# A change to a kernel

A Trainium2 kernel in raw Bass. Each change is traced through the code before it is run; then its result is given, and at the end why.

## The inputs

The reference program's inputs, by name, type and shape:

~~~text
x: float32 [8, 512, 2048]
itok_B_3_7: int32 [8]
L0_cond_weight: float32 [8, 2048, 2048]
L0_ffn_W_res: float32 [16, 2048]
L0_ffn_W_pre: float32 [4, 2048]
L0_ffn_W_post: float32 [4, 2048]
L0_ffn_H_res_base: float32 [4, 4]
L0_ffn_H_pre_base: float32 [4]
L0_ffn_H_post_base: float32 [4]
L0_ffn_gate: float32 [1]
L0_ffn_W_branch: float32 [512, 512]
~~~

## The kernel

This version passes the check below. Parts that the changes do not touch are left out, as marked.

~~~python
from contextlib import ExitStack
import numpy as np
import concourse.bass as bass
from concourse import mybir
F32 = mybir.dt.float32
F32R = mybir.dt.float32r
I32 = mybir.dt.int32
ACT = mybir.ActivationFunctionType
ALU = mybir.AluOpType
AX = mybir.AxisListType.X
P = 128
BATCHES, TOKENS, DIM = 8, 512, 2048
ADAPTERS = 8
STREAMS = 4
C = DIM // STREAMS
TILES = TOKENS // P
CHUNKS = DIM // P
UNIT_CHUNKS = 2
PASS_UNITS = CHUNKS // UNIT_CHUNKS
UNITS = STREAMS * PASS_UNITS
LO_SLOTS = 4
HI_SLOTS = 4
AHEAD = 2
NRES = STREAMS * STREAMS
NLOGIT = NRES + 2 * STREAMS
GATE = NLOGIT
MIX_PAIRS = TILES * 2
OUT_SLOTS = 4
RMS_EPS = 1.1920929e-07
TAU = 0.1
# ... lines 31 to 44 stand in the diff
GATHER_AT = 5
X_AT = {28: (0,), 29: (1,), 30: (2,), 31: (3,), 32: (4,), 33: (5,), 34: (6, 7)}
RMS_AT = 0
# ... lines 48 to 71 left out
    for U, count in table.items():
# ... lines 73 to 78 left out
ASKS, DONES = 9, 10
GROUPS, GROUP = 4, P // 4
END_PLANES = TILES * GROUPS
ROWMAX, LOG, SUM, COLMAX, A, B, INV = range(7)
def build(nc, xt, xn, wt, ids, wall, base, wb, kept, out):
    ctx = ExitStack()
    with ctx:
# ... lines 86 to 89 left out
        def sem(name):
            return ctx.enter_context(nc.semaphore(name))
        def raw_and_low(name, shape):
            place = nc.sbuf_base
# ... lines 94 to 97 left out
        grouped = nc.alloc_sbuf_tensor_at("grouped", [P, GROUPS, TILES, C], F32,
# ... lines 99 to 103 left out
        cond = sb("cond", [P, 2, STREAMS, TILES, C])
        piece = sb("piece", [P, OUT_SLOTS, 2, C])
# ... lines 106 to 114 left out
        ident = sb("ident", [P, P])
        pair_sum = sb("pair_sum", [2 * NLOGIT, NLOGIT])
        base_sb = sb("base_sb", [P, NLOGIT + 1])
        logit = sb("logit", [P, TILES, NLOGIT])
# ... lines 119 to 128 left out
        late_own = nc.alloc_sbuf_tensor_at("late_own", [P, LATE_OWN, 2, C], F32,
# ... lines 130 to 133 left out
        spread_kern = nc.alloc_sbuf_tensor_at("spread_kern", [
            P, GROUPS, TILES * STREAMS, STREAMS], F32, offset=end_kern)
        own_kern = nc.alloc_sbuf_tensor_at("own_kern", [P, GROUPS, TILES * STREAMS], F32,
                                           offset=end_kern + GROUPS * TILES * NRES * 4)
        end_minus = end_kern + GROUPS * TILES * (NRES + STREAMS) * 4
        minus_ident = nc.alloc_sbuf_tensor_at("minus_ident", [P, P], F32R, offset=end_minus)
# ... lines 140 to 152 stand in the diff
        late_x = w_raw[:, 0:2, :, :].rearrange("p s k c -> p (s k) c")
        assert len(late_out) == LATE_SLOTS
        assert CHUNKS == END_PLANES and LO_SLOTS == OUT_SLOTS == TILES == STREAMS
        acc = [ps(f"acc{t}", [P, C]) for t in range(TILES)]
# ... lines 157 to 163 stand in the diff
        base_in, wall_in, wb_in = sem("base_in"), sem("wall_in"), sem("wb_in")
        const_hi, const_ready = sem("const_hi"), sem("const_ready")
# ... lines 166 to 180 left out
        act_ask, act_done = sem("act_ask"), sem("act_done")
        gate_exp, gate_ready = sem("gate_exp"), sem("gate_ready")
# ... lines 183 to 189 stand in the diff
        cond_grouped = sem("cond_grouped")
        matrix_ready, kern_spread = sem("matrix_ready"), sem("kern_spread")
        mix_block_ready, block_mixed = sem("mix_block_ready"), sem("block_mixed")
        out_ready = sem("out_ready")
        late_turned, late_hi_ready = sem("late_turned"), sem("late_hi_ready")
        late_taken, late_lo_ready = sem("late_taken"), sem("late_lo_ready")
        late_post_ready = sem("late_post_ready")
# ... lines 197 to 203 stand in the diff
        mixed = sem("mixed")
        y_spread = sem("y_spread")
# ... lines 206 to 209 left out
        def wait_unit(eng, b, unit):
            n, u = divmod(unit, PASS_UNITS)
            if isinstance(b, int) and b * UNITS + unit < 0:
                return
            if u < PASS_UNITS - 1:
                eng.wait_ge(unit_done, (b * STREAMS + n) * (PASS_UNITS - 1) + u + 1)
            else:
                eng.wait_ge(acc_done, (b * STREAMS + n + 1) * TILES)
# ... lines 218 to 227 left out
        def _(sp):
            def index(value):
                return value if isinstance(value, int) else sp.snap(value)
            def adapter_of(b):
                return sp.value_load(ids[0:1, bass.ds(b, 1)], min_val=0, max_val=ADAPTERS - 1)
            def load_weights(adapter, b, unit):
                slot = unit % LO_SLOTS
                place = index(adapter * UNITS + unit % UNITS)
                wait_unit(sp, b, unit - LO_SLOTS)
                sp.dma_start(w_raw[:, slot, :, :],
                             wt[bass.ds(place, 1), :, :]
                             .rearrange("a p (k c) -> (a p) k c", k=UNIT_CHUNKS)
                             ).then_inc(w_in[slot], 16)
            def load_x(b, u):
                place = index(b * PASS_UNITS + u)
                wait_unit(sp, b - 1, 3 * PASS_UNITS + u)
                sp.dma_start(x_raw[:, 2 * u:2 * u + 2, :],
# ... lines 245 to 250 stand in the diff
                for g in range(GROUPS):
                    sp.dma_start(grouped[j * GROUP:(j + 1) * GROUP, g, :, :],
                                 cond[g * GROUP:(g + 1) * GROUP, 1, j, :, :]
# ... lines 254 to 274 stand in the diff
                last = isinstance(b, int) and b == BATCHES - 1
                if not end:
                    for k in range(UNIT_CHUNKS):
                        sp.dma_start(x_raw[:, k, :], xt[0, :, k * TOKENS:(k + 1) * TOKENS]
                                     ).then_inc((x_first_in, x_in[0])[k], 16)
                    adapter = adapter_of(b)
                    for k in range(UNIT_CHUNKS):
                        sp.dma_start(w_raw[:, 0, k, :],
                                     wt[bass.ds(index(adapter * UNITS), 1), :,
# ... lines 284 to 292 left out
                for U in range(UNITS):
# ... lines 294 to 296 left out
                    if not end and U == CONSTANTS_IN:
                        sp.dma_start(wall_raw, wall).then_inc(wall_in, 16)
                        sp.dma_start(wb_raw, wb).then_inc(wb_in, 16)
                        sp.dma_start(base_sb[:], base.to_broadcast([P, NLOGIT + 1])
                                     ).then_inc(base_in, 16)
                    if not last:
                        if unit == UNITS - 1:
                            following = adapter_of(b + 1)
                        if unit >= UNITS:
# ... lines 306 to 311 stand in the diff
                                     ).then_inc(late_kept, 16)
            batches(sp, body, ending)
            for slot in range(OUT_SLOTS):
                sp.wait_ge(stored[slot], (BATCHES - 1) * 2 * 16)
            for slot in range(LATE_SLOTS):
                sp.wait_ge(late_added[slot], len(range(slot, LATES * MIX_PAIRS, LATE_SLOTS)) * 16)
            sp.wait_ge(stored_last, (MIX_PAIRS + 1) * 16)
        @block.gpsimd
        def _(pool):
            nc.gpsimd.memset(ident[:], 0.0).then_inc(ident_zero, 1)
# ... lines 322 to 325 left out
            def add_residual(c, q):
                place, slot = c * MIX_PAIRS + q, q % OUT_SLOTS
                residual = xn[bass.ds(place, 1), :, :].rearrange("a p (s c) -> (a p) s c", s=2)
                pool.wait_ge(y_spread, (place + 1) * 2)
                nc.gpsimd.dma_start(piece[:, slot, :, :], residual, accum_op=ALU.add
                                    ).then_inc(residual_in[slot], 16)
            def store(c, q):
                pool.wait_ge(mixed, 1 + c * MIX_PAIRS + q + 1)
                nc.gpsimd.dma_start(out[bass.ds(c * MIX_PAIRS + q, 1), :, :]
# ... lines 335 to 337 left out
            def add_late(r):
                late, q = divmod(r, MIX_PAIRS)
                place, slot = (BATCHES - 2 - late) * MIX_PAIRS + q, r % LATE_SLOTS
                pool.wait_ge(late_spread, (r + 1) * 2)
                pool.wait_ge(stored[q % OUT_SLOTS], (place // OUT_SLOTS + 1) * 16)
                nc.gpsimd.dma_start(out[bass.ds(place, 1), :, :]
# ... lines 344 to 358 stand in the diff
                                    xn[(BATCHES - 1) * MIX_PAIRS + q, :, :]
                                    .rearrange("p (e c) -> p e c", e=2),
                                    accum_op=ALU.add).then_inc(end_added[q], 16)
            for b in range(1, BATCHES):
                spread_at = SPREAD_AT_LATE if b - 1 >= FIRST_LATE else SPREAD_AT
                for U in range(UNITS):
                    for q in range(MIX_PAIRS):
                        if b > 1 and stores_at(b - 2)[q] + 1 == U + UNITS:
                            store(b - 2, q)
                        if stores_at(b - 1)[q] + 1 == U:
                            store(b - 1, q)
# ... lines 370 to 394 stand in the diff
            def w_high(b, unit):
                act.wait_ge(w_in[unit % LO_SLOTS],
                            (b * (UNITS // LO_SLOTS) + unit // LO_SLOTS + 1) * 16)
                wait_unit(act, b, unit - HI_SLOTS)
                nc.scalar.activation(w_hi[:, unit % HI_SLOTS, :, :],
                                     w_raw[:, unit % LO_SLOTS, :, :], ACT.Copy
                                     ).then_inc(w_hi_ready, 1)
            def x_high(b, u):
                act.wait_ge(x_in[u], (b + 1) * 16)
# ... lines 404 to 406 left out
            def first_high():
                for k in range(UNIT_CHUNKS):
                    act.wait_ge((x_first_in, x_in[0])[k], 16)
# ... lines 410 to 414 left out
            def evacuate(b, parity, n, t):
# ... lines 416 to 419 left out
                if n == 0 and not (isinstance(b, int) and b < 2):
                    act.wait_ge(mixed, 1 + (b - 1) * MIX_PAIRS)
# ... lines 422 to 431 left out
            def ending():
                b, c = BATCHES, BATCHES - 1
                first_tile, job = FIRST_LATE * TILES, (BATCHES * STREAMS - 1) * TILES
                asks, dones = c * ASKS, c * DONES
                def weigh(o, i, weight, signal):
                    nc.scalar.activation(o, i, ACT.Copy, scale=weight).then_inc(signal, 1)
                def pre_high(t):
                    act.wait_ge(pre_turned, first_tile + t + 1)
                    if t > 0:
                        act.wait_ge(y_ready, first_tile + t)
                    else:
                        act.wait_ge(late_turned, TILES)
                    nc.scalar.activation(end_t[:, 0, :], y_ps[t % 2][:], ACT.Copy
                                         ).then_inc(pre_hi_ready, 1)
                def pre_low(t):
# ... lines 447 to 456 stand in the diff
                              logit[:, t, NRES + STREAMS + i:NRES + STREAMS + i + 1],
                              y_block_ready)
                def copy_y(t):
# ... lines 460 to 480 stand in the diff
                    act.wait_ge(late_post_ready, LATES)
                    for r in range(2 * k, 2 * k + 2):
                        slot = r % LATE_SLOTS
                        if r >= LATE_SLOTS:
# ... lines 485 to 497 stand in the diff
                for k in range(C // P):
                    act.wait_ge(turn_done, job + k + 1)
# ... lines 500 to 503 left out
                    nc.scalar.activation((cond_t, xpre_t)[k % 2][:, 0, :],
                                         (turn_ps, y_ps[0])[k % 2][:], ACT.Copy
                                         ).then_inc(cond_hi_ready, 1)
                    if k == 1:
                        act.wait_ge(cond_ready, job + TILES)
                        nc.scalar.activation(acc[TILES - 1][:], acc[TILES - 1][:], ACT.Square,
                                             accum_out=ssq[:, TILES - 1, STREAMS - 1:STREAMS]
                                             ).then_inc(acc_free, 1)
                        act.wait_ge(ident_ready, 1)
                        nc.scalar.activation(minus_ident[:], ident[:], ACT.Copy, scale=-1.0
# ... lines 514 to 558 stand in the diff
                    act.wait_ge(project_done, job)
                nc.scalar.activation(cond_t[:, 0, :], turn_ps[:], ACT.Copy
# ... lines 561 to 564 left out
            def copy_logits(b, place):
                act.wait_ge(project_done, b * STREAMS * TILES)
                nc.scalar.activation(place[0:2 * NLOGIT, :], logit_ps[0:2 * NLOGIT, :],
                                     ACT.Copy).then_inc(logit_copied, 1)
# ... lines 569 to 576 left out
            def answer_log_step(asks, k):
                ask = asks + (3 if k == 0 else 6)
                if k > 0:
                    answer(ask, vec[:, LOG, :], vec[:, SUM, :], ACT.Ln)
                    ask = ask + 1
                answer(ask, work[:], work[:], ACT.Exp)
                answer(ask + 1, vec[:, LOG, :], vec[:, SUM, :], ACT.Ln)
                answer(ask + 2, work[:], work[:], ACT.Exp)
            def spread_y(c, q):
                slot, (t, p) = q % OUT_SLOTS, divmod(q, 2)
                act.wait_ge(y_ready, c * TILES + t + 1)
                act.wait_ge(stored[slot], (c * MIX_PAIRS + q) // OUT_SLOTS * 16)
# ... lines 589 to 592 left out
            def spread_first_stream(c, side, q):
                slot, (t, p) = q % OUT_SLOTS, divmod(q, 2)
                act.wait_ge(matrix_made, c + 1)
                act.wait_ge(stored[slot], (c * MIX_PAIRS + q) // OUT_SLOTS * 16)
# ... lines 597 to 600 left out
            def body(b, parity, end):
                last = isinstance(b, int) and b == BATCHES - 1
# ... lines 603 to 608 left out
                asks, dones = (b - 1) * ASKS, (b - 1) * DONES
# ... lines 610 to 662 left out
        def _(dve):
# ... lines 664 to 670 left out
            def x_low(b, u):
                dve.wait_ge(x_hi_ready, b * PASS_UNITS + u + 1)
# ... lines 673 to 676 left out
            def constants():
# ... lines 678 to 689 left out
                nc.vector.tensor_reduce(same_stream[:], by_stream, AX, ALU.add
                                        ).then_inc(masks_ready, 1)
                nc.vector.tensor_reduce(same_token[:], ident[:].rearrange(
                    "p (j k) -> p k j", j=STREAMS), AX, ALU.add).then_inc(masks_ready, 1)
                nc.vector.tensor_copy(select[:], by_stream.unsqueeze(2).to_broadcast(
                    [P, GROUPS, STREAMS, GROUP])).then_inc(masks_ready, 1)
# ... lines 696 to 701 left out
                nc.vector.tensor_scalar(gate[:, 2:3], gate[:, 1:2], -1.0, 1.0, ALU.mult,
                                        ALU.add).then_inc(mixed, 1)
# ... lines 704 to 709 left out
            def body(b, parity, end, alone=False):
# ... lines 711 to 718 left out
                def after(number):
                    dve.wait_ge(step, number)
# ... lines 721 to 743 left out
                def mean_square():
                    dve.wait_ge(acc_free, b * STREAMS * TILES)
                    link(reduce(vec[:, 0, 0:TILES], ssq[:], AX, ALU.add))
                    nc.vector.tensor_scalar(vec[:, 0, 0:TILES], vec[:, 0, 0:TILES], 1.0 / DIM,
                                            RMS_EPS, ALU.mult, ALU.add).then_inc(act_ask, 1)
                    asked[1] += 2
                def statistics():
# ... lines 751 to 766 left out
                    tt(heads, heads, head_b, ALU.subtract).then_inc(act_ask, 1)
# ... lines 768 to 775 left out
                def log_step(k):
# ... lines 777 to 786 left out
                    tt(work_r, source, over_rows(ROWMAX), ALU.subtract).then_inc(act_ask, 1)
# ... lines 788 to 853 left out
                def pre_low(t):
                    dve.wait_ge(pre_hi_ready, c * TILES + t + 1)
                    nc.vector.tensor_tensor(xpre_t[:, 1, :], y_ps[t % 2][:],
                                            xpre_t[:, 0, :].bitcast(F32), ALU.subtract
                                            ).then_inc(pre_lo_ready, 1)
                def mix_term(c, side, q, j):
                    (t, p), slot = divmod(q, 2), q % OUT_SLOTS
                    first_term = 1 if c >= FIRST_LATE else 0
                    if j == first_term:
                        dve.wait_ge(residual_in[slot], (c * 2 + q // OUT_SLOTS + 1) * 16)
# ... lines 864 to 876 left out
                def share_ending():
                    for k in range(C // P):
                        job = (BATCHES * STREAMS - 1) * TILES + k
                        parts = (cond_t, xpre_t)[k % 2]
# ... lines 881 to 892 left out
                    dve.wait_ge(masks_ready, 3)
                    link(tt(spread_kern[:], logit_ps[:, 0:GROUPS * TILES * NRES].rearrange(
                        "p (g f j) -> p g f j", g=GROUPS, j=STREAMS),
                            same_stream[:].unsqueeze(1).unsqueeze(1).to_broadcast(
                                [P, GROUPS, TILES * STREAMS, STREAMS]), ALU.mult))
                    link(reduce(own_kern[:], spread_kern[:], AX, ALU.add))
                    def block_of(t):
                        weights = own_kern[:, :, t * STREAMS:(t + 1) * STREAMS]
                        tt(mix_block[:, t, :, :].rearrange("p g (i k) -> p g i k", i=STREAMS),
                           weights.unsqueeze(3).to_broadcast([P, GROUPS, STREAMS, GROUP]),
                           same_token[:].unsqueeze(1).unsqueeze(1).to_broadcast(
# ... lines 904 to 920 stand in the diff
                if first:
                    dve.wait_ge(first_hi_ready, UNIT_CHUNKS)
# ... lines 923 to 928 left out
                for U in range(UNITS):
                    n, u = divmod(U, PASS_UNITS)
# ... lines 931 to 983 left out
        def _(pe):
            def half_unit(b, U, half):
# ... lines 986 to 988 left out
                if n == 0 and not half:
                    pe.wait_ge(x_lo_ready, b * PASS_UNITS + u + 1)
                for t in range(half * TILES // 2, (half + 1) * TILES // 2):
# ... lines 992 to 1002 left out
                    if u == PASS_UNITS - 1:
                        mm.then_inc(acc_done, 1)
                if half and u < PASS_UNITS - 1:
                    mm.then_inc(unit_done, 1)
            def unit_by_product(u):
# ... lines 1008 to 1025 left out
                mm.then_inc(unit_done, 1)
            def turn(source, plane_job, k):
# ... lines 1028 to 1031 left out
                for t in range(TILES):
                    mm = nc.tensor.transpose(turn_ps[:, t * P:(t + 1) * P],
                                             source[:, t, k * P:(k + 1) * P], ident[:])
                mm.then_inc(turn_done, 1)
            def project(n, k, job, parts=cond_t):
                pe.wait_ge(cond_lo_ready, job + 1)
                chunk = n * (C // P) + k
                nc.tensor.matmul(logit_ps[0:2 * NLOGIT, :], wall_sb[:, chunk, :],
                                 parts[:, 0, :], start=(chunk == 0), stop=False,
                                 skip_group_check=True)
                mm = nc.tensor.matmul(logit_ps[0:NLOGIT, :], wall_sb[:, chunk, 0:NLOGIT],
                                      parts[:, 1, :], start=False, stop=(chunk == CHUNKS - 1),
                                      skip_group_check=True)
                mm.then_inc(project_done, 1)
            def gather(b, place):
                pe.wait_ge(logit_copied, b)
                for t in range(TILES):
                    mm = nc.tensor.matmul(turn_ps[:, t * NLOGIT:(t + 1) * NLOGIT],
                                          place[0:2 * NLOGIT, t * P:(t + 1) * P], pair_sum[:],
                                          start=True, stop=True)
                mm.then_inc(logit_gathered, 1)
            def turn_pre(c, t):
# ... lines 1054 to 1056 left out
                for k in range(C // P):
                    cols = slice(k * P, (k + 1) * P)
                    mm = nc.tensor.transpose(y_ps[t % 2][:, cols], xpre[:, 0, cols], ident[:])
                mm.then_inc(pre_turned, 1)
            def branch(c, t, bank):
                pe.wait_ge(pre_lo_ready, c * TILES + t + 1)
                for k in range(C // P):
                    cols = slice(k * P, (k + 1) * P)
                    high, low = xpre_t[:, 0, cols], xpre_t[:, 1, cols]
                    for m, (stationary, half) in enumerate(((high, 0), (high, 1), (low, 0))):
                        mm = nc.tensor.matmul(bank[:], stationary, wb_sb[:, half, k, :],
                                              start=(k == 0 and m == 0),
                                              stop=(k == C // P - 1 and m == 2))
                mm.then_inc(y_ready, 1)
            def ending():
                first_tile, job = FIRST_LATE * TILES, (BATCHES * STREAMS - 1) * TILES
                def turn_last(k):
# ... lines 1074 to 1079 left out
                    for t in range(TILES):
                        if k == 0 and t == TILES - 1:
                            pe.wait_ge(cond_ready, job + TILES)
                        mm = nc.tensor.transpose((turn_ps, y_ps[0])[k % 2][:, t * P:(t + 1) * P],
# ... lines 1084 to 1100 stand in the diff
                    pe.wait_ge(pre_hi_ready, first_tile + t + 1)
                    nc.tensor.matmul(y_ps[t % 2][:], minus_ident[:], end_t[:, 0, :],
                                     start=False, stop=True, skip_group_check=True
                                     ).then_inc(pre_taken, 1)
                def turn_late(k):
                    late, t = divmod(k, TILES)
                    if late == 0:
                        pe.wait_ge(pre_ready, (BATCHES - 2) * TILES + t + 1)
                    else:
                        pe.wait_ge(late_back, 16)
                    if k == 1:
                        pe.wait_ge(logit_copied, BATCHES)
                    if k == 2:
                        pe.wait_ge(stats_read, BATCHES)
                    if k > 2:
                        pe.wait_ge(late_lo_ready, k - 1)
                    for m in range(C // P):
                        cols = slice(m * P, (m + 1) * P)
                        mm = nc.tensor.matmul(late_turn[k][:, cols], (xpre, late_x)[late][:, t, cols],
                                              ident[:], start=(m == 0), stop=(m == C // P - 1),
                                              skip_group_check=True)
                    mm.then_inc(late_turned, 1)
                def take_late(k):
                    pe.wait_ge(minus_ready, 1)
                    pe.wait_ge(late_hi_ready, k + 1)
                    nc.tensor.matmul(late_turn[k][:], minus_ident[:], late_parts[k % 2][:, 0, :],
                                     start=False, stop=True, skip_group_check=True
                                     ).then_inc(late_taken, 1)
                def multiply(parts, bank):
                    for k in range(C // P):
                        cols = slice(k * P, (k + 1) * P)
                        high, low = parts[:, 0, cols], parts[:, 1, cols]
                        for m, (stationary, half) in enumerate(((high, 0), (high, 1), (low, 0))):
                            mm = nc.tensor.matmul(bank[:], stationary, wb_sb[:, half, k, :],
                                                  start=(k == 0 and m == 0),
                                                  stop=(k == C // P - 1 and m == 2))
                    return mm
                def branch_late(k):
# ... lines 1139 to 1160 stand in the diff
                    for g in range(GROUPS):
                        mm = nc.tensor.matmul(logit_ps[:, g * width:(g + 1) * width],
                                              select[:, g, :, :].rearrange("p j k -> p (j k)"),
# ... lines 1164 to 1178 stand in the diff
                        turn_last(k + 1)
                    project(STREAMS - 1, k, job + k, (cond_t, xpre_t)[k % 2])
                turn_late(0)
# ... lines 1182 to 1216 stand in the diff
                    U, half = divmod(H, 2)
                    n = U // PASS_UNITS
                    if end or U >= BY_PRODUCT:
                        half_unit(b, U, half)
                    elif half == 0:
                        unit_by_product(U)
                    if n > 0 or end:
                        job = (b * STREAMS + n - 1) * TILES
                        plane, side = (n - 1, parity) if n > 0 else (STREAMS - 1, 1 - parity)
                        at = H % (2 * PASS_UNITS)
# ... lines 1227 to 1245 left out
def kernel(x, itok_B_3_7, L0_cond_weight, L0_ffn_W_res, L0_ffn_W_pre, L0_ffn_W_post,
# ... lines 1247 to 1254 left out
    xn = x.reshape(BATCHES, TILES, P, 2, 2 * C).transpose(0, 1, 3, 2, 4)
    xn = xn.reshape(BATCHES, MIX_PAIRS, P, 2 * C).copy()
# ... lines 1257 to 1280 left out
    last = got[-1].reshape(TILES, 2, STREAMS, GROUP, 2, C).transpose(0, 1, 4, 3, 2, 5)
# ... lines 1282 to 1285 left out
~~~

## The check

Each version is built for the chip and then run in the instruction-level simulator with its race detector on. The run must end, and the outputs must be finite and agree with the reference within bounds. A version can fail by a data race, a semaphore race, a deadlock, NaN or inf, wrong values, a read of memory that it has not written, or a refusal by the build. The simulator fills memory that was never written with NaN and refuses most reads of bytes that still belong to an earlier tile.

## Change 1, to the kernel above

~~~diff
--- before.py
+++ after.py
@@ -31,14 +31,16 @@
 LATES = 2
 FIRST_LATE = BATCHES - 1 - LATES
 LATE_TILES = LATES * TILES
-LATE_OWN, LATE_SLOTS = 3, 5
+LATE_OWN, LATE_SLOTS = 3, 11
+COPIED = 10
+MIX_ORDER = tuple(range(COPIED, 16)) + tuple(range(COPIED))
+BLOCK_ORDER = (2, 3, 0, 1)
 BLOCKS = 2
 FAST = 24
 FIRST_X = 3
 CONSTANTS_IN, CONSTANTS_AT = 2, 6
 BY_PRODUCT = 2
 WARM_UP = 32
-SUMS_AFTER = 2
 TURN_AT = {True: (0, 1, 2, 3), False: (1, 5, 8, 11)}
 PROJECT_AT = {True: (1, 2, 3, 4), False: (4, 8, 11, 15)}
 SPLIT_AT = {True: (0, 0, 1, 1), False: (1, 3, 4, 6)}
@@ -140,13 +142,16 @@
         assert end_minus + P * 4 <= (
             w_hi_place + HI_SLOTS * UNIT_CHUNKS * C * 4)
         end_out = x_raw
-        end_c, end_term = cond[:, 1, :, :, :], cond[:, 0, :, :, :]
+        end_c = cond[:, 1, :, :, :]
+        pre_diag = cond[:, 0, 0, :, :].rearrange("p t (j m) -> p t j m", j=STREAMS)
         mix_block = w_raw[:, 0:2, :, :].rearrange("p s k c -> p (s k c)").rearrange(
             "p (t g m) -> p t g m", g=GROUPS, m=P)
         y_block = w_raw[:, 2:4, :, :].rearrange("p s k c -> p (s k c)").rearrange(
             "p (t g m) -> p t g m", g=GROUPS, m=P)
         y_sb = piece[:].rearrange("p s e c -> p (s e) c")
         late_out = [late_own[:, i, :, :] for i in range(LATE_OWN)]
+        for j in range(1, STREAMS):
+            late_out += [cond[:, 0, j, 2 * h:2 * h + 2, :] for h in range(2)]
         late_out += [piece[:, i, :, :] for i in range(OUT_SLOTS // 2, OUT_SLOTS)]
         end_t = nc.alloc_sbuf_tensor_at("end_t", [P, 2, C], F32R, offset=xpre_place)
         late_parts = (cond_t, xpre_t)
@@ -157,7 +162,8 @@
         logit_ps = ps("logit_ps", [P, C])
         turn_ps = ps("turn_ps", [P, C])
         y_ps = [ps(f"y_ps{i}", [P, C]) for i in range(2)]
-        end_bank = acc + y_ps
+        end_bank = (turn_ps, acc[3], acc[0], acc[1], acc[2], y_ps[0], y_ps[1], logit_ps)
+        sum_bank = acc[TILES - 1]
         late_turn = [y_ps[1]] + [(turn_ps, logit_ps)[k % 2] for k in range(1, LATE_TILES)]
         w_in = [sem(f"w_in{i}") for i in range(LO_SLOTS)]
         x_in = [sem(f"x_in{i}") for i in range(PASS_UNITS)]
@@ -183,7 +189,7 @@
         pre_ready, pre_turned = sem("pre_ready"), sem("pre_turned")
         pre_hi_ready, pre_lo_ready = sem("pre_hi_ready"), sem("pre_lo_ready")
         y_ready = sem("y_ready")
-        pre_weighed, pre_taken = sem("pre_weighed"), sem("pre_taken")
+        pre_spread, pre_taken = sem("pre_spread"), sem("pre_taken")
         minus_ready, masks_ready = sem("minus_ready"), sem("masks_ready")
         y_copied, y_block_ready = sem("y_copied"), sem("y_block_ready")
         base_summed, base_ready = sem("base_summed"), sem("base_ready")
@@ -197,7 +203,6 @@
         late_y_ready, late_spread = sem("late_y_ready"), sem("late_spread")
         late_added = [sem(f"late_added{i}") for i in range(LATE_SLOTS)]
         matrix_made = sem("matrix_made")
-        pre_summed = [sem(f"pre_summed{i}") for i in range(TILES)]
         late_kept, late_back = sem("late_kept"), sem("late_back")
         end_added = [sem(f"end_added{i}") for i in range(MIX_PAIRS)]
         step = sem("step")
@@ -245,6 +250,10 @@
                              xt[bass.ds(place, 1), :, :]
                              .rearrange("a p (k s) -> (a p) k s", k=UNIT_CHUNKS)
                              ).then_inc(x_in[u], 16)
+            def load_last_residual(q):
+                wait_unit(sp, BATCHES - 1, 3 * PASS_UNITS + q)
+                sp.dma_start(end_out[:, 2 * q:2 * q + 2, :], xn[(BATCHES - 1) * MIX_PAIRS + q, :, :]
+                             .rearrange("p (e c) -> p e c", e=2)).then_inc(x_in[q], 16)
             def group_cond(j):
                 if j == STREAMS - 1:
                     sp.wait_ge(cond_ready, BATCHES * STREAMS * TILES)
@@ -254,21 +263,22 @@
                                  ).then_inc(cond_grouped, 16)
             def store_planes(n, number):
                 q, e = divmod(n, 2)
-                sp.wait_ge(out_ready, n + number)
+                sp.wait_ge(out_ready, MIX_ORDER.index(n) + number)
                 sp.dma_start(out[(BATCHES - 1) * MIX_PAIRS + q, :, e * C:(e + number) * C]
                              .rearrange("p (e c) -> p e c", e=number),
                              end_out[:, n:n + number, :]).then_inc(stored_last, 16)
             def ending():
+                load_last_residual(MIX_PAIRS - 1)
                 sp.wait_ge(acc_done, BATCHES * STREAMS * TILES)
                 sp.wait_ge(late_kept, 16)
                 sp.dma_start(late_x, kept.rearrange("p (t c) -> p t c", t=TILES)
                              ).then_inc(late_back, 16)
                 for j in range(STREAMS):
                     group_cond(j)
-                for q in range(MIX_PAIRS - 1):
-                    store_planes(2 * q, 2)
-                for e in range(2):
-                    store_planes(END_PLANES - 2 + e, 1)
+                for n in MIX_ORDER[0:END_PLANES - 2:2]:
+                    store_planes(n, 2)
+                for n in MIX_ORDER[END_PLANES - 2:]:
+                    store_planes(n, 1)
             def rows(t, place):
                 return t[bass.ds(place, 1), :, :].rearrange("a p (s c) -> (a p) s c", s=2)
             def body(b, parity, end):
@@ -306,6 +316,8 @@
                             load_weights(following, b, unit)
                     if not last and U > 3 * PASS_UNITS:
                         load_x(b + 1, U - 3 * PASS_UNITS - 1)
+                    if last and U - 3 * PASS_UNITS - 1 in range(COPIED // 2, MIX_PAIRS):
+                        load_last_residual(U - 3 * PASS_UNITS - 1)
                     if last and U == 0:
                         sp.wait_ge(pre_ready, (FIRST_LATE + 1) * TILES)
                         sp.dma_start(kept.rearrange("p (t c) -> p t c", t=TILES), xpre[:]
@@ -344,15 +356,6 @@
                                     .rearrange("a p (s c) -> (a p) s c", s=2),
                                     late_out[slot], accum_op=ALU.add
                                     ).then_inc(late_added[slot], 16)
-            def sum_pre(t, j):
-                pool.wait_ge(pre_weighed, (t + 1) * STREAMS)
-                if j > 1:
-                    pool.wait_ge(pre_summed[t], (j - 1) * 16)
-                nc.gpsimd.dma_start(end_term[:, 0, t, :], end_term[:, j, t, :], accum_op=ALU.add
-                                    ).then_inc(pre_summed[t], 16)
-            def add_late_tile(k):
-                add_late(2 * k)
-                add_late(2 * k + 1)
             def add_end(q):
                 pool.wait_ge(base_ready, 2 * q + 2)
                 nc.gpsimd.dma_start(end_out[:, 2 * q:2 * q + 2, :],
@@ -370,25 +373,20 @@
                         if U == spread_at[q]:
                             add_residual(b - 1, q)
             store(BATCHES - 2, MIX_PAIRS - 1)
-            sum_pre(0, 1)
-            sum_pre(1, 1)
-            sum_pre(0, 2)
-            sum_pre(2, 1)
-            sum_pre(1, 2)
-            add_late_tile(0)
-            sum_pre(0, 3)
-            sum_pre(3, 1)
-            sum_pre(2, 2)
-            sum_pre(1, 3)
-            add_late_tile(1)
-            sum_pre(3, 2)
-            sum_pre(2, 3)
-            add_late_tile(2)
-            sum_pre(3, 3)
-            for k in range(3, LATE_TILES):
+            def add_late_tile(k):
+                add_late(2 * k)
+                add_late(2 * k + 1)
+            for k in range(4):
                 add_late_tile(k)
-            for q in range(MIX_PAIRS):
-                add_end(q)
+            add_end(0)
+            add_end(1)
+            add_late_tile(4)
+            add_end(2)
+            add_late_tile(5)
+            add_late_tile(6)
+            add_end(3)
+            add_end(4)
+            add_late_tile(7)
         @block.scalar
         def _(act):
             nc.scalar.preload_act_table_set("natural_log_exp_and_others")
@@ -447,10 +445,10 @@
                     act.wait_ge(pre_taken, t + 1)
                     nc.scalar.activation(end_t[:, 1, :], y_ps[t % 2][:], ACT.Copy
                                          ).then_inc(pre_lo_ready, 1)
-                def weigh_streams(t):
+                def spread_pre(t):
                     for j in range(STREAMS):
-                        weigh(end_term[:, j, t, :], end_c[:, j, t, :],
-                              logit[:, t, NRES + j:NRES + j + 1], pre_weighed)
+                        weigh(pre_diag[:, t, j, :], ident[:],
+                              logit[:, t, NRES + j:NRES + j + 1], pre_spread)
                 def spread_post(t):
                     for i in range(STREAMS):
                         weigh(y_block[:, t, :, i * GROUP:(i + 1) * GROUP], select[:, :, i, :],
@@ -460,21 +458,18 @@
                     act.wait_ge(y_ready, first_tile + t + 1)
                     nc.scalar.activation(y_sb[:, t, :], y_ps[t % 2][:], ACT.Copy
                                          ).then_inc(y_copied, 1)
-                def late_halves(k):
-                    parts = late_parts[k % 2]
+                def late_high(k):
                     act.wait_ge(late_turned, k + 1)
                     if k < 2:
                         act.wait_ge(project_done, job + C // P)
                     else:
                         act.wait_ge(late_y_ready, k - 1)
-                    nc.scalar.activation(parts[:, 0, :], late_turn[k][:], ACT.Copy
+                    nc.scalar.activation(late_parts[k % 2][:, 0, :], late_turn[k][:], ACT.Copy
                                          ).then_inc(late_hi_ready, 1)
+                def late_low(k):
                     act.wait_ge(late_taken, k + 1)
-                    nc.scalar.activation(parts[:, 1, :], late_turn[k][:], ACT.Copy
+                    nc.scalar.activation(late_parts[k % 2][:, 1, :], late_turn[k][:], ACT.Copy
                                          ).then_inc(late_lo_ready, 1)
-                def pre_halves(t):
-                    pre_high(t)
-                    pre_low(t)
                 def spread_late(k):
                     late, t = divmod(k, TILES)
                     act.wait_ge(late_y_ready, k + 1)
@@ -485,13 +480,13 @@
                             act.wait_ge(late_added[slot], r // LATE_SLOTS * 16)
                         for s in range(2):
                             i = 2 * (r % 2) + s
-                            nc.scalar.activation(late_out[slot][:, s, :], acc[k % TILES][:],
+                            nc.scalar.activation(late_out[slot][:, s, :], acc[k % 3][:],
                                                  ACT.Copy, scale=late_post[:, late, t, i:i + 1]
                                                  ).then_inc(late_spread, 1)
                 def copy_base(n):
                     act.wait_ge(base_summed, n + 1)
-                    nc.scalar.activation(end_out[:, n, :], end_bank[n % len(end_bank)][:],
-                                         ACT.Copy).then_inc(base_ready, 1)
+                    nc.scalar.activation(end_out[:, n, :], sum_bank[:], ACT.Copy
+                                         ).then_inc(base_ready, 1)
                 act.wait_ge(acc_done, job + TILES)
                 nc.scalar.activation(cond[:, 1, STREAMS - 1, TILES - 1, :], acc[TILES - 1][:],
                                      ACT.Copy).then_inc(cond_ready, 1)
@@ -514,45 +509,66 @@
                                              ).then_inc(minus_ready, 1)
                 answer_rms(asks, dones)
                 copy_logits(b, end_logit)
-                late_halves(0)
+                late_high(0)
+                late_low(0)
                 answer_softmaxes(asks)
+                late_high(1)
                 answer_log_step(asks, 0)
-                late_halves(1)
                 act.wait_ge(mixed, 1 + c * MIX_PAIRS)
-                weigh_streams(0)
-                late_halves(2)
-                weigh_streams(1)
-                late_halves(3)
-                weigh_streams(2)
+                spread_pre(0)
+                late_low(1)
+                spread_pre(1)
+                late_high(2)
+                spread_post(0)
+                spread_late(0)
+                pre_high(0)
+                spread_pre(2)
+                pre_low(0)
+                late_low(2)
+                late_high(3)
+                spread_late(1)
+                spread_post(1)
+                spread_pre(3)
                 for slot in range(OUT_SLOTS):
                     act.wait_ge(stored[slot], (BATCHES - 1) * 2 * 16)
-                spread_late(0)
-                late_halves(4)
-                weigh_streams(3)
-                spread_late(1)
-                late_halves(5)
+                copy_y(0)
+                pre_high(1)
+                spread_post(2)
+                spread_post(3)
+                pre_low(1)
+                late_low(3)
+                copy_base(0)
+                late_high(4)
                 spread_late(2)
-                late_halves(6)
+                copy_y(1)
+                copy_base(1)
                 spread_late(3)
-                pre_halves(0)
-                late_halves(7)
+                copy_base(2)
+                late_low(4)
+                pre_high(2)
+                answer_log_step(asks, 1)
+                copy_base(3)
+                pre_low(2)
+                copy_base(4)
                 spread_late(4)
-                answer_log_step(asks, 1)
-                copy_y(0)
-                pre_halves(1)
+                late_high(5)
+                late_high(6)
+                copy_y(2)
+                late_low(5)
+                copy_base(5)
+                late_low(6)
+                pre_high(3)
                 spread_late(5)
-                copy_y(1)
-                pre_halves(2)
+                copy_base(6)
                 spread_late(6)
-                copy_y(2)
-                pre_halves(3)
+                copy_base(7)
+                pre_low(3)
+                late_high(7)
+                copy_base(8)
+                copy_y(3)
+                late_low(7)
+                copy_base(9)
                 spread_late(7)
-                spread_post(0)
-                copy_y(3)
-                for t in range(1, TILES):
-                    spread_post(t)
-                for n in range(END_PLANES):
-                    copy_base(n)
             def split_turned(job):
                 act.wait_ge(turn_done, job + 1)
                 if not (isinstance(job, int) and job == 0):
@@ -904,17 +920,23 @@
                                [P, GROUPS, STREAMS, GROUP]), ALU.mult
                            ).then_inc(mix_block_ready, 1)
                     def add_base(n):
-                        dve.wait_ge(end_added[n // 2], 16)
-                        dve.wait_ge(block_mixed, n + 1)
-                        tt(end_out[:, n, :], end_bank[n % len(end_bank)][:], end_out[:, n, :],
+                        bank = end_bank[MIX_ORDER.index(n) % len(end_bank)]
+                        if n < COPIED:
+                            dve.wait_ge(end_added[n // 2], 16)
+                        else:
+                            dve.wait_ge(x_in[n // 2], (BATCHES + 1) * 16)
+                        dve.wait_ge(block_mixed, MIX_ORDER.index(n) + 1)
+                        tt(end_out[:, n, :], bank[:], end_out[:, n, :],
                            ALU.add).then_inc(out_ready, 1)
                     dve.wait_ge(late_turned, LATE_TILES)
-                    block_of(0)
-                    for t in range(TILES):
-                        if t + 1 < TILES:
-                            block_of(t + 1)
-                        for g in range(GROUPS):
-                            add_base(t * GROUPS + g)
+                    block_of(BLOCK_ORDER[0])
+                    block_of(BLOCK_ORDER[1])
+                    for place, n in enumerate(MIX_ORDER):
+                        if place == 2:
+                            block_of(BLOCK_ORDER[2])
+                        if place == 6:
+                            block_of(BLOCK_ORDER[3])
+                        add_base(n)
                 if alone:
                     share_ending()
                     return
@@ -1084,17 +1106,19 @@
                                                  end_c[:, STREAMS - 1, t, k * P:(k + 1) * P],
                                                  ident[:])
                     mm.then_inc(turn_done, 1)
-                def turn_last_pre(t):
-                    pe.wait_ge(pre_summed[t], (STREAMS - 1) * 16)
+                def weigh_and_turn(t):
+                    pe.wait_ge(pre_spread, (t + 1) * STREAMS)
                     if t == 1:
                         pe.wait_ge(late_lo_ready, 1)
                     if t > 1:
                         pe.wait_ge(y_copied, t - 1)
                     for k in range(C // P):
                         cols = slice(k * P, (k + 1) * P)
-                        mm = nc.tensor.matmul(y_ps[t % 2][:, cols], end_term[:, 0, t, cols],
-                                              ident[:], start=(k == 0), stop=(k == C // P - 1),
-                                              skip_group_check=True)
+                        for j in range(STREAMS):
+                            mm = nc.tensor.matmul(y_ps[t % 2][:, cols], end_c[:, j, t, cols],
+                                                  pre_diag[:, t, j, :], start=(k == 0 and j == 0),
+                                                  stop=(k == C // P - 1 and j == STREAMS - 1),
+                                                  skip_group_check=True)
                     mm.then_inc(pre_turned, 1)
                 def take_pre(t):
                     pe.wait_ge(minus_ready, 1)
@@ -1139,22 +1163,35 @@
                     pe.wait_ge(late_lo_ready, k + 1)
                     if k == 0:
                         pe.wait_ge(acc_free, BATCHES * STREAMS * TILES)
-                    if k >= TILES:
-                        pe.wait_ge(late_spread, (k - TILES + 1) * STREAMS)
-                    multiply(late_parts[k % 2], acc[k % TILES]).then_inc(late_y_ready, 1)
+                    if k > 2:
+                        pe.wait_ge(late_spread, (k - 2) * STREAMS)
+                    multiply(late_parts[k % 2], acc[k % 3]).then_inc(late_y_ready, 1)
                 def branch_last(t):
                     pe.wait_ge(pre_lo_ready, first_tile + t + 1)
                     multiply(end_t, y_ps[t % 2]).then_inc(y_ready, 1)
+                def y_product(n, bank):
+                    pe.wait_ge(y_block_ready, (n // GROUPS + 1) * STREAMS)
+                    pe.wait_ge(y_copied, n // GROUPS + 1)
+                    return nc.tensor.matmul(bank[:], y_block[:, n // GROUPS, n % GROUPS, :],
+                                            y_sb[:, n // GROUPS, :], start=True, stop=False,
+                                            skip_group_check=True)
                 def sum_base(n):
-                    t, bank = n // GROUPS, n % len(end_bank)
-                    pe.wait_ge(y_block_ready, (t + 1) * STREAMS)
-                    if n == 0:
+                    if n > 0:
+                        pe.wait_ge(base_ready, n)
+                    y_product(n, sum_bank).then_inc(base_summed, 1)
+                def keep_base(n):
+                    bank = end_bank[MIX_ORDER.index(n)]
+                    if bank is turn_ps:
+                        pe.wait_ge(late_lo_ready, LATE_TILES - 1)
+                    elif bank is sum_bank:
+                        pe.wait_ge(base_ready, COPIED)
+                    elif bank is acc[2]:
+                        pe.wait_ge(late_spread, (LATE_TILES - 2) * STREAMS)
+                    elif bank is acc[0]:
+                        pe.wait_ge(late_spread, (LATE_TILES - 1) * STREAMS)
+                    elif bank is acc[1]:
                         pe.wait_ge(late_spread, LATE_TILES * STREAMS)
-                    if n >= len(end_bank):
-                        pe.wait_ge(base_ready, n - len(end_bank) + 1)
-                    nc.tensor.matmul(end_bank[bank][:], y_block[:, t, n % GROUPS, :],
-                                     y_sb[:, t, :], start=True, stop=True
-                                     ).then_inc(base_summed, 1)
+                    y_product(n, bank)
                 def spread_matrix():
                     pe.wait_ge(matrix_ready, 1)
                     width = TILES * NRES
@@ -1164,15 +1201,14 @@
                                               kern[:], start=True, stop=True)
                     mm.then_inc(kern_spread, 1)
                 def mix_group(n):
-                    t, bank = n // GROUPS, n % len(end_bank)
-                    pe.wait_ge(mix_block_ready, t + 1)
-                    if n < len(end_bank):
-                        pe.wait_ge(base_ready, max(range(n, END_PLANES, len(end_bank))) + 1)
-                    if n >= len(end_bank):
-                        pe.wait_ge(out_ready, n - len(end_bank) + 1)
-                    nc.tensor.matmul(end_bank[bank][:], mix_block[:, t, n % GROUPS, :],
-                                     grouped[:, n % GROUPS, t, :], start=True, stop=True
-                                     ).then_inc(block_mixed, 1)
+                    tile, place = n // GROUPS, MIX_ORDER.index(n)
+                    pe.wait_ge(mix_block_ready, BLOCK_ORDER.index(tile) + 1)
+                    if place >= len(end_bank):
+                        pe.wait_ge(out_ready, place - len(end_bank) + 1)
+                    nc.tensor.matmul(end_bank[place % len(end_bank)][:],
+                                     mix_block[:, tile, n % GROUPS, :],
+                                     grouped[:, n % GROUPS, tile, :], start=(n < COPIED),
+                                     stop=True, skip_group_check=True).then_inc(block_mixed, 1)
                 turn_last(0)
                 for k in range(C // P):
                     if k + 1 < C // P:
@@ -1182,35 +1218,56 @@
                 gather(BATCHES, end_logit)
                 take_late(0)
                 turn_late(1)
+                turn_late(2)
                 branch_late(0)
-                for k in range(1, 6):
-                    take_late(k)
-                    turn_late(k + 1)
-                    branch_late(k)
-                turn_last_pre(0)
+                take_late(1)
+                weigh_and_turn(0)
+                turn_late(3)
+                branch_late(1)
+                take_pre(0)
+                take_late(2)
+                weigh_and_turn(1)
+                branch_last(0)
+                branch_late(2)
+                pe.wait_ge(masks_ready, 3)
+                take_pre(1)
+                take_late(3)
+                sum_base(0)
+                turn_late(4)
+                branch_last(1)
+                sum_base(1)
+                branch_late(3)
+                sum_base(2)
+                take_late(4)
+                weigh_and_turn(2)
+                sum_base(3)
+                branch_late(4)
+                take_pre(2)
+                sum_base(4)
+                turn_late(5)
+                turn_late(6)
+                weigh_and_turn(3)
+                branch_last(2)
+                take_late(5)
+                sum_base(5)
                 take_late(6)
-                take_pre(0)
+                branch_late(5)
+                sum_base(6)
+                branch_late(6)
+                sum_base(7)
+                take_pre(3)
                 turn_late(7)
-                branch_late(6)
-                branch_last(0)
-                turn_last_pre(1)
+                sum_base(8)
+                branch_last(3)
                 take_late(7)
+                sum_base(9)
+                keep_base(10)
                 branch_late(7)
-                take_pre(1)
-                branch_last(1)
-                for t in range(2, TILES):
-                    turn_last_pre(t)
-                    take_pre(t)
-                    branch_last(t)
-                pe.wait_ge(masks_ready, 3)
-                pe.wait_ge(y_copied, TILES)
-                for n in range(END_PLANES - SUMS_AFTER):
-                    sum_base(n)
+                for n in (12, 14, 15, 13, 11):
+                    keep_base(n)
                 spread_matrix()
-                for n in range(END_PLANES - SUMS_AFTER, END_PLANES):
-                    sum_base(n)
                 pe.wait_ge(cond_grouped, GROUPS * STREAMS * 16)
-                for n in range(END_PLANES):
+                for n in MIX_ORDER:
                     mix_group(n)
             def body(b, parity, end):
                 for H in range(2 * UNITS):
~~~

### Trace

1. The hunks in order.
   - Constants: `LATE_SLOTS` goes 5→11; `COPIED=10`, `MIX_ORDER`, `BLOCK_ORDER` are new.
   - `end_term` goes; `pre_diag` views `cond[:,0,0]`; six late slots go into `cond[:,0,1..3]`.
   - `end_bank` becomes an eight-bank tuple, `sum_bank=acc[3]`.
   - `pre_weighed`→`pre_spread`; `pre_summed` goes.
   - SP: `load_last_residual` into x_raw planes 10..15 on `x_in[5..7]`; store order changes.
   - Pool: `sum_pre` goes; `add_end` runs for q=0..4 only, interleaved with late tiles.
   - ACT: late halves split, `spread_pre`, `acc[k % 3]`, `copy_base` from `sum_bank`, new order.
   - DVE: `add_base` and `block_of` follow the new orders.
   - PE: `weigh_and_turn`, `y_product`, `keep_base`, `mix_group`, new order.

2. Slot counts. `late_out` holds 3 + 3·2 + 2 = 11 entries, so the assertion holds. There are 16 late pairs; slots 0..4 serve two, and the final SP wait uses `len(range(slot, 16, 11))`, which gives 2 or 1 accordingly. The reuse wait `r // LATE_SLOTS * 16` is 16 for r=11..15, meeting adds of r=0..4, all among Pool's first four tiles.

3. Are cond side 0 bytes free? `pre_diag` and slots 3..8 cover distinct j. ACT waits `mixed, 1 + c * MIX_PAIRS` (57) before `spread_pre(0)`, and every new write on that side follows it in ACT's queue. The old `end_term` writes, which covered the same bytes, stood behind that same wait. The readers of the late slots are Pool DMAs gated by `late_spread`. That overlay closes.

4. Do the moved `stored` waits leave a piece slot unguarded? They now follow `spread_late(1)`. Tiles 0 and 1 are r=0..3, slots 0..3: three `late_own` entries and one in cond. Piece slots are late slots 9 and 10, first written at r=9, tile 4. `copy_y(0)`, writing piece slots 0 and 1, stands after the waits. The place of `late_own` is on a left-out line, so nothing more is claimed about it.

5. Weighted transposition. `pre_diag[:,t,j,:]` is ident scaled per token; the matmul gives `end_c[token,col] * weight` at [col, token], accumulated over j. Only k=0,j=0 starts. The Trainium skill's PSUM page says `first_mm` clears bits over the whole bank and a later matmul overwrites where the bit is clear, so k=1..3 with j=0 overwrite and j=1..3 add. `pre_spread >= (t+1)*4` matches four increments per tile. `end_c` is complete because `turn_last(0)` waited `cond_ready, job + TILES`.

6. Is `end_t`, lying over xpre, written too early? `pre_high(0)` still waits `late_turned, TILES`: all four turns of xpre are complete. For t>0, `y_ready` of tile t-1 covers the previous reader. y_ps[1] is freed for t=1 by `late_lo_ready, 1`; t=2,3 wait `y_copied` 1 and 2.

7. Late banks. `late_turn[k]` for k=2,4,6 is turn_ps and for k=1,3,5,7 logit_ps. `turn_late(k)` waits `late_lo_ready, k-1`, so the low copy of k-2 is done. `branch_late(k)` on `acc[k % 3]` waits `late_spread` (k-2)·4: k=3 needs 4, k=7 needs 20, the spread of k-3 in each case. `late_high(k)` waits branch k-2 before reusing its part.

8. Kept planes. n=10..15 take places 0..5: turn_ps, acc[3], acc[0], acc[1], acc[2], y_ps[0].
   - turn_ps: last late user k=6, `late_lo_ready >= 7`.
   - acc[3]: `base_ready >= 10`.
   - acc[2]: last late user k=5, 24.
   - acc[0]: k=6, 28.
   - acc[1]: k=7, 32.
   - y_ps[0]: its last reader is `copy_y(2)`, and n=15 waits `y_copied` 4.
   
   No other group touches these banks before `mix_group(10..15)` with `start=False`, so bits are set and the product adds. Places 6 and 7 (n=0,1) start afresh on y_ps[1] and logit_ps. logit_ps is read by DVE for `spread_kern` before any `mix_block_ready`, so the wait of 3 covers it.

9. Does `sum_bank` race? `sum_base(n)` waits `base_ready, n`; `copy_base(n)` waits `base_summed, n+1`. A strict handshake over 0..9. The first write follows `acc_free` in `branch_late(0)`. ACT reads a group with `stop=False` and `skip_group_check=True`; the skill says that on hardware `last_mm` has no observable effect and a synchronised mid-group read is allowed.

10. Queue cycle check, ACT against PE.
   - First: late_low(1) needs take 1; PE `weigh_and_turn(0)` needs `spread_pre(0)`, earlier on ACT. `turn_late(3)` needs late_low(1). `pre_high(0)` then meets both.
   - `pre_low(0)` follows take_pre(0), then take_late(2), `branch_last(0)`, `branch_late(2)` after late_low(2); copy_y(0) follows.
   - Middle: take_pre(1) needs pre_high(1), take_late(3) needs late_high(3), both ahead of `pre_low(1)` and `late_low(3)`. sum_base(0) frees copy_base(0). `branch_late(4)` needs late_low(4) and late_spread 8; take_pre(2) meets pre_high(2), freeing `pre_low(2)`; copy_base(4) meets sum_base(4).
   - PE turns 5 and 6 need late_low 3 and 4; ACT's late_high 5 and 6 need branches 3 and 4.
   - take 5, sum 5, take 6, branch 5 meet late_low(5), copy_base(5), late_low(6), spread_late(5).
   - End: turn 7, sum 8, branch_last(3), take 7, sum 9 meet late_high(7), copy_base(8), copy_y(3), late_low(7), copy_base(9). `branch_late(7)` then frees `spread_late(7)`.
   
   Pool's `add_end(0)` follows late tiles 0..3, while ACT's first late reuse needs only r=0. No cycle appears.

11. Residual loads. U=30 and 31 give q=5,6; `ending` gives q=7. Each waits the last unit reading that x pair: units 29, 30 and acc_done 128. Eight batch loads leave `x_in` at 128; the new one makes 144, `(BATCHES+1)*16`. ACT's older 128 wait precedes PE's use and thus the increment. Planes 0..9 get copy_base followed by accumulation.

12. Output order. DVE forms blocks 2, 3, then 0 before place 2 and 1 before place 6; PE's first needs are places 0, 2, 6, 10, with waits 1, 2, 3, 4. Place 10 also needs `out_ready` 3, available earlier. mix_block lies over late_x, and `late_turned, 8` still guards it. SP stores 10,12,14,0,2,4,6 in pairs at out_ready 2,4,...,14, then 8 and 9 at 15 and 16: nine increments, matching `(MIX_PAIRS + 1) * 16`.

13. Are post weights ready for the earlier `spread_post(0)`? It now precedes `answer_log_step(asks, 1)`, but follows softmaxes and all of log step 0. `heads` gets its subtraction in `statistics`; the finishing lines are left out. The already used pre weights rely on the same earlier point, but that does not prove the post columns; no printed line contradicts it.

14. Weighing. No printed line opens a fault. The riskiest new access is the accumulation on kept banks; `late_spread` 24/28/32, `late_lo_ready` 7 and `base_ready` 10 close it. Residual doubt lies in the left-out placements and the post-weight completion. The forecast is a pass.

Verdict before the run: it passes the check (chance of passing: 79 in 100).

### Result

The version passed the check. It also gave the right result on a Trainium2 chip.

## Why change 1 passed

A near version failed with a data race:

~~~text
RaceCondition: Single-core race (core 0)
WRITE(piece) without proper synchronization with prior op READ(piece) that updates stored2 to 224, but this WRITE only waited on stored2 >= 208. The prior op is SDMA packets on SWDGE queue 0 (qPoolDynamic) engines 0,1,2,3,4,5,6,7,8,9,10,11,12,13,14,15 (#110 on engine 0).
Prior Instruction I-2731 :  PL DMACopy wait:S[mixed]>=56 out=[dt.float32@out_set+7077888:[[1024, 128], [1, 1024]]] in=[dt.float32@piece_set+2048:[[4096, 128], [1, 1024]]] queue=qPoolDynamic mode=Copy oob_is_err=True cce_op=AluOpType.bypass single_packet=False ant_dge_precooked=False  update:S[stored2]+=16
[cut]
~~~

From that version to this one:

~~~diff
--- before.py
+++ after.py
@@ -151,7 +151,7 @@
         y_sb = piece[:].rearrange("p s e c -> p (s e) c")
         late_out = [late_own[:, i, :, :] for i in range(LATE_OWN)]
-        late_out += [piece[:, i, :, :] for i in range(OUT_SLOTS // 2, OUT_SLOTS)]
         for j in range(1, STREAMS):
             late_out += [cond[:, 0, j, 2 * h:2 * h + 2, :] for h in range(2)]
+        late_out += [piece[:, i, :, :] for i in range(OUT_SLOTS // 2, OUT_SLOTS)]
         end_t = nc.alloc_sbuf_tensor_at("end_t", [P, 2, C], F32R, offset=xpre_place)
         late_parts = (cond_t, xpre_t)
~~~

The easiest place to break was the reuse of `piece` as late output space. `for slot in range(OUT_SLOTS): act.wait_ge(stored[slot], (BATCHES - 1) * 2 * 16)`, a wait for 224, now stands after `spread_late(1)`; `copy_y(0)` follows it, so anything before it must not write `piece`.

The order of `late_out` keeps that true. Three `late_own` entries come first, then six in `cond`, then `piece` at slots 9 and 10. `spread_late(0)` and `spread_late(1)` use r=0..3, thus slots 0..3. Slot 9 is first written at r=9 in `spread_late(4)`, after the waits.

The near version put `piece` at slots 3 and 4. There r=3, in `spread_late(1)`, writes `piece[:, 2]` before the wait. The message cuts off the write instruction, but that is the likely one. The named prior, I-2731, reads `piece_set+2048` (slot 2) and waits `mixed` 56, which is `store(6, 6)`; it raises `stored2` to 224. The write had seen only 208, the value `(6 * 8 + 6) // 4 * 16` that ACT's earlier wait for that slot asks.

The rule, from the message, is that a write needs proper synchronization with the earlier reader, here a wait reaching the value that the reader's completion sets.

The early slots in `cond` stand behind `act.wait_ge(mixed, 1 + c * MIX_PAIRS)`, 57.

The trace in hindsight. Step 4 decided it: the moved waits follow `spread_late(1)`, and slots 9 and 10 come after them. It found the exact hazard the near version hit.

Step 4 is false in one detail: "`copy_y(0)`, writing piece slots 0 and 1". `y_sb[:, 0, :]` is only the first half of slot 0; the four `copy_y` calls together fill slots 0 and 1.

Step 13 rested on left-out lines for the post weights, and step 4 left the place of `late_own` open. The passing simulator run, and the right result on the chip, leave no sign of a fault in either.

To carry over. When a change moves a wait that frees a reused buffer, or reorders the slot list that includes that buffer, list which slots are written before the wait and check that none of them lies in the buffer.
